# A change to a kernel

A Trainium2 kernel in raw Bass. Each change is traced through the code before it is run; then its result is given, and at the end why.

## The inputs

From the reference program:

~~~python
kernel_name = 'mk_conv_preact_d1_conv_nchw256_r2_ec796a'
_drawn_inputs = setup_inputs
def setup_inputs(seed: int=0):
    np.random.seed(seed)
    _w = jnp.asarray
    def _rec_inputs():
        import jax
        import jax.numpy as jnp
        _gk = jax.random.key(seed)
        x = -0.0002928 + 1 * jax.random.normal(jax.random.fold_in(_gk, 1), (4, 128, 32, 32), jnp.float32)
        return x
    x = _rec_inputs()
    def _L0_conv_setup():
        import jax, jax.numpy as jnp
        import numpy as np
        THRESHOLD = 10.0
        K = 24
        EPS = 1e-09
        BN_EPS = 1e-05
        key = jax.random.key(seed)
        k0, k1, k2, k3 = jax.random.split(key, 4)
        B, C, H, W = (4, 128, 32, 32)
        x = jax.random.normal(k0, (B, C, H, W), jnp.float32)
        fc_w = jax.random.normal(k1, (C, C), jnp.float32) * (1.0 / np.sqrt(C))
        fc_b = jax.random.normal(k2, (C,), jnp.float32) * 0.01
        dist_w = jax.random.normal(k3, (32, C), jnp.float32) * (1.0 / np.sqrt(C))
        bn_gamma = jnp.ones((C,), jnp.float32)
        bn_beta = jnp.zeros((C,), jnp.float32)
        return {'x': x, 'fc_w': fc_w, 'fc_b': fc_b, 'dist_w': dist_w, 'bn_gamma': bn_gamma, 'bn_beta': bn_beta}
    _L0_conv_all = _L0_conv_setup()
    _L0_conv_in = {k: v for k, v in _L0_conv_all.items() if k in ('fc_w', 'fc_b', 'dist_w', 'bn_gamma', 'bn_beta')}
    del _L0_conv_all
    return {'x': x, 'L0_conv_fc_w': _L0_conv_in['fc_w'], 'L0_conv_fc_b': _L0_conv_in['fc_b'], 'L0_conv_dist_w': _L0_conv_in['dist_w'], 'L0_conv_bn_gamma': _L0_conv_in['bn_gamma'], 'L0_conv_bn_beta': _L0_conv_in['bn_beta']}
def setup_inputs(seed=0):
    import zlib
    import numpy as np
    out = dict(_drawn_inputs(seed))
    spreads = {'L0_conv_bn_gamma': (1.0, 0.2), 'L0_conv_bn_beta': (0.0, 0.1)}
    factors = {}
    for name, (base, spread) in spreads.items():
        noise = np.random.default_rng([zlib.crc32(name.encode()), seed]).standard_normal(out[name].shape)
        drawn = base * np.exp(spread * noise) if base else spread * noise
        out[name] = jnp.asarray(drawn.astype(out[name].dtype))
    for name, factor in factors.items():
        out[name] = (out[name] * factor).astype(out[name].dtype)
    return out
~~~

## The kernel

This version passes the check below. Parts that the changes do not touch are left out, as marked.

~~~python
from contextlib import ExitStack
import concourse.bass as bass
from concourse import mybir
from concourse.alu_op_type import AluOpType as ALU
import numpy as np
ACT = mybir.ActivationFunctionType
AX = mybir.AxisListType
F32 = mybir.dt.float32
BF16 = mybir.dt.bfloat16
I32 = mybir.dt.int32
P = 128
B, C, N, E = 4, 128, 1024, 32
TILES = N // P
ALL = B * TILES
HALF = N // 2
TH = TILES // 2
# ... lines 17 to 19 left out
CHUNKS = N // CHUNK
GROUP = 4
GN_EPS, BN_EPS, DEG_EPS = 1e-5, 1e-5, 1e-9
assert GN_EPS == BN_EPS
KEYS = 8
HS = TILES
SIGNS = 3
THRS = 4
FLAGS = 4
# ... lines 29 to 36 stand in the diff
ROWS = E + 2
SECOND = P // 2
LAST_IN = -float(np.nextafter(np.float32(100), np.float32(200))) / 2
FIRST_OUT = -float(np.nextafter(np.float32(-2 * LAST_IN), np.float32(200))) / 2
FULL = N - 2 * NEAREST
UNDER = P * FULL - 0.5
# ... lines 43 to 48 left out
C_GROUP, C_IDENT, C_SQ, C_LR = 0, P, 2 * P, 3 * P
C_ONE = C_LR + 4
C_END = C_ONE + 1
def constants():
# ... lines 53 to 56 left out
    for row in (0, SECOND):
        for copy in (0, SECOND):
            c[row:row + E, C_SQ + copy + E:C_SQ + copy + E + 2] = -0.5
        c[row:row + E, C_LR] = c[row:row + E, C_LR + 2] = 1.0
        c[row + E, C_LR + 1] = c[row + E + 1, C_LR] = 1.0
        c[row + E, C_LR + 2] = c[row + E + 1, C_LR + 3] = 1.0
    return c
def halves():
    return [(h, slice(h * HALF, (h + 1) * HALF)) for h in range(2)]
def build(nc, x, fc_wT, fc_b, dist_wide, gamma, beta, const, norm_rows, inv_rows, out):
    ctx = ExitStack()
    with ctx:
        def sb(name, shape, dt=F32):
            return ctx.enter_context(nc.sbuf_tensor(name, shape, dt))
# ... lines 71 to 74 left out
        x_sb = sb("x_sb", [P, B, N])
        xn = sb("xn", [P, B, N])
        y = xn
        cst = sb("cst", [P, C_END])
        wT = sb("wT", [P, C])
        dW = sb("dW", [P, P])
        gb = sb("gb", [P, 2])
        bias = sb("bias", [P, 1])
        ident_b = sb("ident_b", [P, P], BF16)
        gn_stats = sb("gn_stats", [P, B, 2, 6])
        gn_mv = sb("gn_mv", [P, B, 2])
        gn_dm = sb("gn_dm", [P, B])
        gn_q = sb("gn_q", [P, B])
        gn_nm = sb("gn_nm", [P, B])
        gn_sd = sb("gn_sd", [P, B])
        gn_rs = sb("gn_rs", [P, B])
# ... lines 91 to 99 stand in the diff
        x32 = sb("x32", [P, N])
        xr32 = sb("xr32", [P, N])
        xp = sb("xp", [P, XBUFS, TILES, PIECES * C + 1], BF16)
        key = sb("key", [P, KEYS, N])
        cand = sb("cand", [P, 2, CHUNKS, 8])
        cwork = sb("cwork", [P, 2, CHUNKS * 8])
# ... lines 106 to 109 left out
        work = sb("work", [P, N])
        sign = sb("sign", [P, SIGNS, N], BF16)
        H = sb("H", [P, HS, N], BF16)
        HT = sb("HT", [P, 2, TILES, N], BF16)
# ... lines 114 to 117 left out
        t32 = sb("t32", [P, N])
        tr32 = sb("tr32", [P, N])
        tp = sb("tp", [P, 2, PIECES, N], BF16)
        dvb = sb("dvb", [P, 2, N])
        prod = sb("prod", [P, 2, HALF])
        bn_st = sb("bn_st", [P, B * 2 + 1, 6])
        bn_mv = sb("bn_mv", [P, 2])
        centre = sb("centre", [P, 2])
        bn_s = sb("bn_s", [P, 4])
        pg = ps("pg", [P, 2, HALF])
# ... lines 128 to 135 stand in the diff
                 "bn_affine silu_done summed filler_set").split()
        s = {n: sem("s_" + n) for n in names}
        ht_in = [sem(f"s_ht_in{t}") for t in range(TILES)]
        def x_cols(b, t, q, wide=C):
            at = q * C + (q > 0)
            return xp[:, b % XBUFS, t, at:at + wide]
        T_GROUPS = [[(0, 3), (3, 1)], [(4, 2), (6, 2)]]
        def flag_at(k):
            row = k % FLAGS * (P // FLAGS)
            return misc[row:row + 1, 0:1]
        def least_at(k):
            row = k % FLAGS * (P // FLAGS)
            return least[row:row + 1, 0:1]
# ... lines 149 to 151 left out
        def pairs_of_step(b, t):
            got = []
            k = b * TILES + t + AHEAD
            if k < ALL:
                got.append(("key", k // TILES, k % TILES))
            if (B - 1, 0) in X_STEPS.get(b * TILES + t, []):
                got.append(("x", B - 1, 0))
            return got
        pair = {f: p for p, f in enumerate(first_pairs + [f for b in range(B) for t in range(TILES)
                                                           for f in pairs_of_step(b, t)])}
        po_pair = {("emb", 0): 0, ("x", 0): 1, ("emb", 1): 2, ("x", 1): 3, ("emb", 2): 4, ("x", 2): 5, ("emb", 3): 6}
        def x_bank(b, h):
# ... lines 164 to 173 stand in the diff
            return [(0, HALF), (HALF, 3 * HALF // 2), (3 * HALF // 2, N)] if b == B - 1 else [(0, HALF), (HALF, N)]
        def out_bank(b, i):
            a, z = parts(b)[i]
            return (pt if b == B - 1 else po)[:, i, 0:z - a]
        SILUS = [(b, a, z) for b in range(B) for a, z in ([(0, HALF), (HALF, N)] if b == 0 else
                                                          parts(b) if b == B - 1 else [(0, N)])]
        SUMS = [(b, a, z) for b in range(B) for a, z in parts(b)]
        def silus_before(b, z):
            return 1 + [sb == b and sa < z <= sz for sb, sa, sz in SILUS].index(True)
        @block.sync
        def _(sp):
            sp.dma_start(x_sb[:, 0, 0:HALF], x[0, :, 0:HALF]).then_inc(s["x_in0"], 16)
            sp.dma_start(cst[:, :], const).then_inc(s["const_in"], 16)
            sp.wait_ge(s["x_in0"], 32)
# ... lines 188 to 199 stand in the diff
                sp.wait_ge(s["rdv_ready"], b + 1)
                sp.dma_start(inv_rows[b, :].rearrange("(t p) -> p t", p=P), rdv[:, b, :],
                             allow_slow_non_contiguous=True).then_inc(s["rdv_out"], 16)
            def inverse_in(b):
                if b > 1:
                    sp.wait_ge(s["o_used"], 2 * (b - 1))
                sp.wait_ge(s["rdv_out"], 16 * (b + 1))
                sp.dma_start(dvb[:, b % 2, :], inv_rows[b:b + 1, :].to_broadcast([P, N])).then_inc(s["dvb_in"], 16)
            def transpose(b, t):
                k = b * TILES + t
                if t == 0 and b > 1:
                    sp.wait_ge(s["o_ready"], 2 * (b - 1))
                sp.wait_ge(s["h_ready"], k + 1)
                sp.dma_start_transpose(HT[:, b % 2, :, t * P:(t + 1) * P], H[:, k % HS, :])\
# ... lines 214 to 218 left out
            for b in range(B):
                for t in range(TILES):
# ... lines 221 to 223 left out
                    for step, image in EMB_STEPS.items():
                        if image > 1 and b * TILES + t == step + 2 - LAG:
                            norms_out(image)
                        if image > 1 and b * TILES + t == step + 3 - LAG:
# ... lines 228 to 230 left out
            for i, (b, a, z) in enumerate(SUMS):
                sp.wait_ge(s["summed"], i + 1)
                sp.dma_start(out[b, :, a:z], y[:, b, a:z]).then_inc(s["out_done"], 16)
            sp.wait_ge(s["out_done"], 16 * len(SUMS))
        @block.tensor
        def _(pe):
            ident = cst[:, C_IDENT:C_IDENT + P]
            group = cst[:, C_GROUP:C_GROUP + P]
            sqsum = cst[:, C_SQ:C_SQ + P]
            def group_means(k, a, z):
                pe.wait_ge(s["gstat"], k + 1)
                pe.matmul(g_sums[k][:, 0:z - a], group, gn_mv[:, a:z, 0], start=True, stop=True).then_inc(s["gmean"], 1)
            def group_variances(k, a, z):
                pe.wait_ge(s["gdm"], k + 1)
                pe.matmul(g_sums[k][:, B:B + z - a], group, gn_q[:, a:z], start=True, stop=True).then_inc(s["gvar"], 1)
            def bank_free(p, h):
                if p > 0:
                    pe.wait_ge(s["drained"], 2 * (p - 1) + h + 1)
            def po_free(item, h):
                if po_pair[item] > 0:
                    pe.wait_ge(s["po_drained"], 2 * (po_pair[item] - 1) + h + 1)
            def embed(b):
# ... lines 253 to 270 stand in the diff
                if ("x", b) in po_pair:
                    po_free(("x", b), h)
                else:
                    bank_free(pair["x", b, 0], h)
                for i in range(TH):
                    n = h * HALF + i * P
                    mm = pe.matmul(x_bank(b, h)[:, i * C:(i + 1) * C], xn[:, b, n:n + P], wT[:, :], start=True, stop=True,
                                   skip_group_check=True)
# ... lines 279 to 301 stand in the diff
                if k >= FLAGS:
                    pe.wait_ge(s["flag_read"], k - FLAGS + 1)
                pe.matmul(flag_at(k), low[:, k % THRS:k % THRS + 1], cst[:, C_ONE:C_ONE + 1], start=True,
                          stop=True).then_inc(s["flagged"], 1)
            def scatter(k):
                b, t = divmod(k, TILES)
                if t == 0:
                    pe.wait_ge(s["x_lo"], 2 * (b + 1))
                    if b == 0:
                        pe.wait_ge(s["ones_cols"], 1)
                        pe.wait_ge(s["gsd"], 3)
# ... lines 313 to 315 left out
                for j in range(TILES):
                    lhs = H[:, k % HS, j * P:(j + 1) * P]
                    at = j % T_BLOCKS * (C + 1)
                    for q in range(PIECES):
                        wide = C + 1 if q == 0 else C
                        mm = pe.matmul(pt[:, j // T_BLOCKS, at:at + wide], lhs, x_cols(b, t, q, wide),
                                       start=(t == 0 and j % T_BLOCKS == 0 and q == 0),
                                       stop=(t == TILES - 1 and q == PIECES - 1), skip_group_check=True)
                mm.then_inc(s["h_used"], 1)
# ... lines 325 to 330 left out
            def gather(b, n):
                for i in range(gathered[b], gathered[b] + n):
# ... lines 333 to 337 left out
                    if q == 0 and j == 0 and b == 0:
                        pe.wait_ge(s["po_drained"], 2 * po_pair["emb", B - 1] + part + 1)
                    if q == 0 and j == 0 and 0 < b < B - 1:
                        pe.wait_ge(s["o_used"], 2 * (b - 1) + part + 1)
                    if part == 0 and j % TH == 0:
                        pe.wait_ge(s[("t_hi", "t_mid", "t_lo")[q]], 2 * b + j // TH + 1)
                    mm = pe.matmul(out_bank(b, part), tp[:, b % 2, q, j * C:(j + 1) * C],
                                   HT[:, b % 2, j, a:z], start=(j == 0 and q == 0),
                                   stop=(j == TILES - 1 and q == PIECES - 1), skip_group_check=True)
                    if q == PIECES - 1 and j == TILES - 1:
                        mm.then_inc(s["o_ready"], 1)
                gathered[b] += n
            def spread_inverse(b):
                pe.wait_ge(s["rdv_ready"], b + 1)
                for h in range(2):
                    pe.wait_ge(s["drained"], 2 * (len(pair) - 1) + h + 1)
                    for i in range(TH):
                        t = h * TH + i
                        mm = pe.matmul(pg[:, h, i * P:(i + 1) * P], rdv[:, b, t:t + 1].to_broadcast([P, P]), ident,
                                       start=True, stop=True, skip_group_check=True)
                    mm.then_inc(s["spread"], 1)
            def keep_busy(n):
                for i in range(n):
                    pe.matmul(pt[:, 1, :], filler[:, 0:P], filler[:, :], start=True, stop=True,
                              skip_group_check=True)
            pe.wait_ge(s["filler_set"], 1)
            keep_busy(12)
            pe.wait_ge(s["const_in"], 16)
# ... lines 366 to 378 left out
                fill_x(0, h)
            fill_key(0, 3)
            group_means(2, 2, B)
            keep_busy(3)
            for b in range(B):
# ... lines 384 to 395 stand in the diff
                        embed(EMB_STEPS[k])
                    if k - 1 in EMB_STEPS:
                        norms(EMB_STEPS[k - 1])
                    for bb, h in X_STEPS.get(k, []):
                        fill_x(bb, h)
# ... lines 401 to 404 left out
                    if (b, t) in GATHER:
                        gather(*GATHER[b, t])
                    if k < LAG:
                        keep_busy(3)
            flag(ALL - 1)
            scatter(ALL - 2)
            scatter(ALL - 1)
# ... lines 412 to 414 left out
        def _(act):
            act.dma_start(x_sb[:, 0, HALF:N], x[0, :, HALF:N]).then_inc(s["x_in0"], 16)
            act.dma_start(dW[:, :], dist_wide).then_inc(s["d_in"], 16)
            act.dma_start(wT[:, :], fc_wT).then_inc(s["w_in"], 16)
            act.dma_start(bias[:, :], fc_b).then_inc(s["w_in"], 16)
            act.dma_start(gb[:, 0:1], gamma).then_inc(s["w_in"], 16)
            act.dma_start(gb[:, 1:2], beta).then_inc(s["w_in"], 16)
            act.wait_ge(s["setup"], 1)
            act.activation(warm[:, :], eps_col[:, :], ACT.Sqrt)
            def group_sd(k, a, z):
# ... lines 425 to 458 stand in the diff
                if ("x", b) in po_pair:
                    act.wait_ge(s["po_filled"], 2 * po_pair["x", b] + h + 1)
                else:
                    act.wait_ge(s["filled"], 2 * pair["x", b, 0] + h + 1)
                if b > 0:
                    act.wait_ge(s["x_lo"], 2 * (b - 1) + h + 1)
                if b >= XBUFS:
                    act.wait_ge(s["h_used"], TILES * (b - XBUFS + 1))
                act.activation(x32[:, cols], x_bank(b, h), ACT.Copy).then_inc(s["x_hi"], 1)
                act.wait_ge(s["x_hi"], 4 * b + 2 * h + 1)
                act.sem_inc(s["po_drained" if ("x", b) in po_pair else "drained"], 1)
                act.activation(x_cols(b, slice(h * TH, (h + 1) * TH), 0),
                               x32[:, cols].rearrange("p (t c) -> p t c", c=C), ACT.Copy).then_inc(s["x_hi"], 1)
            def drain_key(b, t):
                p = pair["key", b, t]
                k = b * TILES + t
                for h, cols in halves():
                    act.wait_ge(s["filled"], 2 * p + h + 1)
                    if h == 0 and k >= KEYS:
                        act.wait_ge(s["key_used"], k - KEYS + 1)
                    act.activation(key[:, k % KEYS, cols], pg[:, h, :], ACT.Copy).then_inc(s["drained"], 1)
            def mark(k):
# ... lines 481 to 484 left out
                act.activation(sign[:, k % SIGNS, :], key[:, k % KEYS, :], ACT.Sign, scale=-KEY_SCALE,
                               bias=thr[:, k % THRS:k % THRS + 1], accum_out=cs[:, b, t:t + 1]).then_inc(s["signed"], 1)
            def t_high(b):
                for h, cols in halves():
# ... lines 489 to 491 left out
                    act.activation(tp[:, b % 2, 0, cols], t32[:, cols], ACT.Copy).then_inc(s["t_hi"], 1)
            def t_middle(b):
                for h, cols in halves():
                    act.wait_ge(s["t_res"], 2 * b + h + 1)
                    act.activation(tp[:, b % 2, 1, cols], tr32[:, cols], ACT.Copy).then_inc(s["t_mid"], 1)
            def spread_copy(b):
                for h, cols in halves():
                    act.wait_ge(s["spread"], h + 1)
# ... lines 500 to 510 stand in the diff
            drain_key(0, 3)
            for b in range(B):
                for t in range(TILES):
                    k = b * TILES + t
                    if k > 0:
                        mark(k - 1)
                    if k == 2:
# ... lines 518 to 526 stand in the diff
                    if k in EMB_STEPS:
                        squares(EMB_STEPS[k])
                    if k - 1 in EMB_STEPS:
                        operands(EMB_STEPS[k - 1], 0)
                    for bb, h in X_STEPS.get(k, []):
                        drain_x(bb, h)
            mark(ALL - 1)
# ... lines 534 to 537 left out
            act.activation(bn_s[:, 0:1], bn_mv[:, 1:2], ACT.Sqrt, bias=eps_col[:, :]).then_inc(s["bn_sd"], 1)
            act.wait_ge(s["bn_affine"], 2)
            for b, a, z in SILUS:
                act.activation(y[:, b, a:z], y[:, b, a:z], ACT.Silu, scale=bn_s[:, 2:3],
                               bias=bn_s[:, 3:4]).then_inc(s["silu_done"], 1)
        @block.gpsimd
        def _(pool):
            pool.memset(filler[:, :], 1.0).then_inc(s["filler_set"], 1)
            pool.memset(eps_col[:, :], GN_EPS).then_inc(s["setup"], 1)
            def normalise(b):
                pool.tensor_scalar(xn[:, b, :], x_sb[:, b, :], gn_nm[:, b:b + 1], gn_rs[:, b:b + 1],
                                   ALU.add, ALU.mult).then_inc(s["xn_ready"], 1)
            def x_tiles(a, h):
# ... lines 551 to 562 stand in the diff
            def t_residual(b):
                for h, cols in halves():
                    pool.wait_ge(s["t_hi"], 2 * b + h + 1)
                    pool.tensor_tensor(tr32[:, cols], t32[:, cols], tp[:, b % 2, 0, cols], ALU.subtract)\
                        .then_inc(s["t_res"], 1)
            def t_low(b):
                for h, cols in halves():
                    pool.wait_ge(s["t_mid"], 2 * b + h + 1)
                    pool.tensor_tensor(tp[:, b % 2, 2, cols], tr32[:, cols], tp[:, b % 2, 1, cols], ALU.subtract)\
                        .then_inc(s["t_lo"], 1)
            def residual(b, h):
                pool.wait_ge(s["o_used"], 2 * b + h + 1)
                pool.tensor_tensor(y[:, b, h * HALF:(h + 1) * HALF], prod[:, h, :], xn[:, b, h * HALF:(h + 1) * HALF],
                                   ALU.add).then_inc(s["y_ready"], 1)
            def adjacency(k):
# ... lines 578 to 581 left out
                pool.tensor_scalar(low[:, k % THRS:k % THRS + 1], cs[:, b, t:t + 1], float(FULL), -float(N), ALU.min,
# ... lines 583 to 586 left out
                pool.tensor_scalar(H[:, k % HS, :], sign[:, k % SIGNS, :], -1.0, -0.5, ALU.add, ALU.mult)\
                    .then_inc(s["clipped"], 1)
            def self_noise(b):
                pool.wait_ge(s["norm_in"], 16 * (b + 1))
                if b > 0:
                    pool.wait_ge(s["noise_made"], 3 * b)
                pool.tensor_scalar(vast[:, :], nsq[:, b, :], -SELF_MOST / SELF_NOISE, LOWEST, ALU.is_lt, ALU.mult)\
                    .then_inc(s["noise_made"], 1)
                pool.tensor_scalar(noise[:, b, :], nsq[:, b, :], SELF_NOISE, HIGHEST, ALU.mult, ALU.min)\
                    .then_inc(s["noise_made"], 1)
                pool.wait_ge(s["noise_made"], 3 * b + 2)
                pool.tensor_tensor(noise[:, b, :], noise[:, b, :], vast[:, :], ALU.add).then_inc(s["noise_made"], 1)
            self_noise(0)
# ... lines 600 to 606 stand in the diff
                for t in range(TILES):
# ... lines 608 to 636 stand in the diff
        @block.vector
        def _(dve):
            chain = [0]
            def signal(ins):
                chain[0] += 1
                ins.then_inc(s["step"], 1)
# ... lines 643 to 645 left out
            def group_stats(a, z):
                for b in range(a, z):
                    for h in range(2):
                        ins = dve.bn_stats(gn_stats[:, b, h, :], x_sb[:, b, h * HALF:(h + 1) * HALF])
                return signal(ins)
            def group_moments(a, z):
                for b in range(a, z):
                    ins = dve.bn_aggr(gn_mv[:, b, :], gn_stats[:, b, :, :])
                ins.then_inc(s["gstat"], 1)
            def group_scale(k, a, z):
                dve.wait_ge(s["gmean"], k + 1)
                moved = signal(dve.tensor_tensor(gn_dm[:, a:z], gn_mv[:, a:z, 0], g_sums[k][:, 0:z - a], ALU.subtract))
                signal(dve.tensor_scalar(gn_nm[:, a:z], g_sums[k][:, 0:z - a], -1.0, None, ALU.mult))
                dve.wait_ge(s["step"], moved)
                for b in range(a, z):
                    ins = dve.scalar_tensor_tensor(gn_q[:, b:b + 1], gn_dm[:, b:b + 1], gn_dm[:, b:b + 1],
                                                   gn_mv[:, b:b + 1, 1], ALU.mult, ALU.add)
                ins.then_inc(s["gdm"], 1)
            def group_inverse(k, a, z):
                dve.wait_ge(s["gsd"], k + 1)
                dve.reciprocal(gn_rs[:, a:z], gn_sd[:, a:z]).then_inc(s["gscale"], 1)
            def candidates(k, chunks):
                if 0 in chunks:
                    dve.wait_ge(s["drained"], 2 * pair["key", k // TILES, k % TILES] + (1 if k == 0 else 2))
                for c in chunks:
                    if k == 0 and c == CHUNKS // 2:
                        dve.wait_ge(s["drained"], 2 * pair["key", 0, 0] + 2)
# ... lines 673 to 675 left out
            def limit(k):
                b, t = divmod(k, TILES)
                def ahead(first, end):
                    if k + 1 < ALL:
                        candidates(k + 1, range(first, end))
                src = cand[:, k % 2, :, :].rearrange("p c e -> p (c e)")
                dve.wait_ge(s["step"], chain[0])
                for r in range(3):
                    found = signal(dve.max(top[:, r, :], src))
                    ahead(4 * r, 4 * r + 2)
                    dve.wait_ge(s["step"], found)
                    if r < 2:
                        dst = cwork[:, r, :]
                        replaced = signal(dve.match_replace(dst, top[:, r, :], src, 2 * FIRST_OUT))
                        ahead(4 * r + 2, 4 * r + 4)
                        dve.wait_ge(s["step"], replaced)
                        src = dst
                if t == 0:
# ... lines 694 to 701 stand in the diff
                dve.tensor_copy(least_at(k), flag_at(k)).then_inc(s["flag_read"], 1)
            def release(k):
                dve.wait_ge(s["flag_read"], k + 1)
                dve.wait_ge(s["clipped"], k + 1)
                under = dve.value_load(least_at(k).bitcast(I32))
# ... lines 707 to 710 left out
                dve.sem_inc(s["h_ready"], 1)
                dve.sem_inc(s["key_used"], 1)
            def pick(k):
# ... lines 714 to 721 left out
                src = keyc
                for r in range(3):
                    then(dve.max(top[:, r, :], src))
                    then(dve.match_replace(work[:, :], top[:, r, :], src, FIRST_OUT))
                    src = work[:, :]
# ... lines 727 to 729 left out
                then(dve.tensor_reduce(picked[:, :], H[:, k % HS, :], AX.X, ALU.add))
                then(dve.tensor_scalar(cs[:, b, t:t + 1], picked[:, :], -2.0, float(N), ALU.mult, ALU.add))
                dve.sem_clear(s["slow_step"])
            def scale_t(b):
# ... lines 734 to 737 left out
                for js, banks, n in ((slice(0, full * T_BLOCKS), slice(0, full), T_BLOCKS),
                                     (slice(full * T_BLOCKS, TILES), slice(full, T_BANKS), TILES - full * T_BLOCKS)):
                    cols = pt[:, banks, C:n * (C + 1):C + 1]
                    ins = dve.tensor_scalar(rde[:, js].rearrange("p (a n) -> p a n", n=n), cols, DEG_EPS, None, ALU.max)
                link(ins)
                link(dve.reciprocal(rde[:, :], rde[:, :]))
                for h, groups in enumerate(T_GROUPS):
                    for j, n in groups:
                        blocks = pt[:, j // T_BLOCKS, j % T_BLOCKS * (C + 1):(j % T_BLOCKS + n) * (C + 1)]
                        ins = dve.tensor_tensor(t32[:, j * C:(j + n) * C].rearrange("p (j c) -> p j c", c=C),
                                                blocks.rearrange("p (j c) -> p j c", c=C + 1)[:, :, 0:C],
                                                rde[:, j:j + n].unsqueeze(2).to_broadcast([P, n, C]), ALU.mult)
                    ins.then_inc(s["t_scaled"], 1)
            def split_last_t(b):
                for h, cols in halves():
                    dve.wait_ge(s["t_hi"], 2 * b + h + 1)
                    dve.tensor_tensor(tr32[:, cols], t32[:, cols], tp[:, b % 2, 0, cols], ALU.subtract)\
                        .then_inc(s["t_res"], 1)
                for h, cols in halves():
                    dve.wait_ge(s["t_mid"], 2 * b + h + 1)
                    dve.tensor_tensor(tp[:, b % 2, 2, cols], tr32[:, cols], tp[:, b % 2, 1, cols], ALU.subtract)\
                        .then_inc(s["t_lo"], 1)
            def invert_dv(b):
                link(dve.tensor_scalar(rdv[:, b, :], cs[:, b, :], -0.5, N / 2, ALU.mult, ALU.add))
                link(dve.tensor_scalar(rdv[:, b, :], rdv[:, b, :], DEG_EPS, None, ALU.max))
                dve.reciprocal(rdv[:, b, :], rdv[:, b, :]).then_inc(s["rdv_ready"], 1)
            def out_part(b, i):
                a, z = parts(b)[i]
                dve.wait_ge(s["o_ready"], 2 * b + i + 1)
                if b > 0:
                    dve.wait_ge(s["y_ready"], 2 * (b - 1) + a // HALF + 1)
                if b < B - 1:
                    dve.wait_ge(s["dvb_in"], 16 * (b + 1))
                else:
                    dve.wait_ge(s["dvb_made"], a // HALF + 1)
                dve.tensor_tensor(prod[:, a // HALF, a % HALF:a % HALF + z - a],
                                  out_bank(b, i), dvb[:, b % 2, a:z], ALU.mult)\
                    .then_inc(s["o_used"], 1)
            def y_stats(b, h):
                dve.wait_ge(s["y_ready"], 2 * b + h + 1)
                return dve.bn_stats(bn_st[:, 2 * b + h, :], y[:, b, h * HALF:(h + 1) * HALF])
            dve.memset(xp[:, :, :, C:C + 1], 1.0).then_inc(s["ones_cols"], 1)
            dve.wait_ge(s["x_in0"], 32)
# ... lines 781 to 783 left out
            group_inverse(0, 0, 1)
            dve.wait_ge(s["gscale"], 1)
            for h, cols in halves():
                dve.tensor_scalar(xn[:, 0, cols], x_sb[:, 0, cols], gn_nm[:, 0:1], gn_rs[:, 0:1], ALU.add, ALU.mult)\
                    .then_inc(s["xn0_ready"], 1)
# ... lines 789 to 802 stand in the diff
            group_inverse(1, 1, 2)
            candidates(0, range(CHUNKS))
            dve.wait_ge(s["step"], group_stats(3, B))
            group_moments(2, B)
            for b in range(B):
                for t in range(TILES):
                    k = b * TILES + t
# ... lines 810 to 831 stand in the diff
            invert_dv(B - 1)
# ... lines 833 to 841 stand in the diff
                link(dve.tensor_tensor(y[:, B - 1, a:z], prod[:, a // HALF, a % HALF:a % HALF + z - a],
                                       xn[:, B - 1, a:z], ALU.add))
                ins = dve.bn_stats(bn_st[:, 2 * (B - 1) + i, :], y[:, B - 1, a:z])
            link(ins)
            dve.bn_aggr(bn_mv[:, :], bn_st[:, :, :]).then_inc(s["stats_done"], 1)
            dve.wait_ge(s["w_in"], 16 * 4)
            dve.wait_ge(s["stats_done"], 1)
            link(dve.tensor_tensor(centre[:, 0:1], bn_mv[:, 0:1], bias[:, :], ALU.add))
            link(dve.tensor_tensor(centre[:, 1:2], bias[:, :], centre[:, 0:1], ALU.subtract))
            link(dve.tensor_tensor(centre[:, 0:1], centre[:, 1:2], gb[:, 0:1], ALU.mult))
            dve.wait_ge(s["bn_sd"], 1)
            link(dve.reciprocal(bn_s[:, 1:2], bn_s[:, 0:1]))
            dve.tensor_tensor(bn_s[:, 2:3], bn_s[:, 1:2], gb[:, 0:1], ALU.mult).then_inc(s["bn_affine"], 1)
            dve.scalar_tensor_tensor(bn_s[:, 3:4], centre[:, 0:1], bn_s[:, 1:2], gb[:, 1:2], ALU.mult, ALU.add)\
                .then_inc(s["bn_affine"], 1)
            for b, a, z in SUMS:
                dve.wait_ge(s["silu_done"], silus_before(b, z))
                dve.tensor_tensor(y[:, b, a:z], y[:, b, a:z], x_sb[:, b, a:z], ALU.add).then_inc(s["summed"], 1)
def kernel(x, L0_conv_fc_w, L0_conv_fc_b, L0_conv_dist_w, L0_conv_bn_gamma, L0_conv_bn_beta):
# ... lines 861 to 863 left out
    dist_wide[:, 0:E] = np.transpose(L0_conv_dist_w)
    dist_wide[:, SECOND:SECOND + E] = np.transpose(L0_conv_dist_w)
    arrays = {
        "x": np.ascontiguousarray(x).reshape(B, C, N),
# ... lines 868 to 877 left out
    out = nc.dram_tensor("out", (B, C, N), F32, kind="ExternalOutput").ap()
    norm_rows = nc.dram_tensor("norm_rows", (B, N), F32, kind="Internal").ap()
    inv_rows = nc.dram_tensor("inv_rows", (B, N), F32, kind="Internal").ap()
    build(nc, *args, norm_rows, inv_rows, out)
    r = run_bass_kernel_spmd(nc, [arrays], core_ids=[0])
    return r.results[0]["out"].reshape(B, C, 32, 32)
~~~

## The check

Each version is built for the chip and then run in the instruction-level simulator with its race detector on. The run must end, and the outputs must be finite and agree with the reference within bounds. A version can fail by a data race, a semaphore race, a deadlock, NaN or inf, wrong values, a read of memory that it has not written, or a refusal by the build. The simulator fills memory that was never written with NaN and refuses most reads of bytes that still belong to an earlier tile. The race detector takes semaphore waits and drains, with what follows from them, as order. Queue order serves between TensorE's matmuls and transposes, except in the row-tile case below; on another engine it does not order a compute instruction's write after an earlier compute instruction's read, whatever the distance. It also counts as data races, when nothing orders them, two engines on one PSUM bank and 32-partition quadrant, reads included; two matmuls from different row tiles of one tiling mode into one bank and quadrant; and two Pool instructions in which different Q7 cores both read or both write the same 16 partitions, the cores being counted from each operand's start partition. A wait on an engine's compute instruction covers its earlier compute instructions. Most reads of SBUF or PSUM bytes last written under another tensor's name are refused, padding included.

## Change 1, to the kernel above

~~~diff
--- before.py
+++ after.py
@@ -29,8 +29,10 @@
 XBUFS = 3
 LAG = 3
 AHEAD = 4
-T_STEP = LAG + 1
+SCALE_STEP = {1: LAG, 2: LAG, 3: LAG}
 EMB_STEPS = {0: 1, 5: 2, 10: 3}
+X_MIDDLE = {1: (0, 1), 4: (1, 0), 5: (1, 1), 9: (2, 0), 10: (2, 1), 19: (3, 0), 24: (3, 1)}
+X_LOW = {2: (0, 1), 5: (1, 0), 6: (1, 1), 10: (2, 0), 11: (2, 1), 23: (3, 0), 25: (3, 1)}
 X_STEPS = {3: [(1, 0)], 4: [(1, 1)], 8: [(2, 0)], 9: [(2, 1)], 18: [(3, 0), (3, 1)]}
 T_BLOCKS = HALF // (C + 1)
 T_BANKS = -(-TILES // T_BLOCKS)
@@ -91,9 +93,9 @@
         eps_col = sb("eps_col", [P, 1])
         warm = sb("warm", [P, 1])
         filler = sb("filler", [P, HALF], BF16)
-        esq = sb("esq", [P, N])
+        esq = sb("esq", [P, HALF])
         left = sb("left", [P, 2, N])
-        right = sb("right", [P, 2, N])
+        right = sb("right", [P, 2, HALF])
         nsq = sb("nsq", [P, B, TILES])
         vast = sb("vast", [P, TILES])
         noise = sb("noise", [P, B, TILES])
@@ -128,8 +130,8 @@
         pt = ps("pt", [P, T_BANKS, HALF])
         po = ps("po", [P, 2, HALF])
         misc = ps("misc", [P, HALF])
-        names = ("const_in d_in w_in x_in0 x_in1 x_in23 out_done setup ones_cols gstat gmean gdm gvar l_first gsd gscale "
-                 "xn0_ready xn_ready filled drained po_filled po_drained e_sq n_filled l0_made l_made r_made norm_out norm_in "
+        names = ("const_in d_in w_in x_in0 x_in1 x_in23 out_done setup ones_cols gstat gmean gdm gvar gsd gscale "
+                 "xn0_ready xn_ready filled drained po_filled po_drained e_sq n_filled l_made r_made norm_out norm_in "
                  "x_hi x_res x_mid "
                  "x_lo limited signed lowered flagged flag_read clipped noise_made key_used h_ready h_used t_scaled t_hi t_res "
                  "t_mid t_lo rdv_ready rdv_out dvb_in spread dvb_made o_ready o_used y_ready step slow_step stats_done bn_sd "
@@ -164,10 +166,12 @@
             return (po if ("x", b) in po_pair else pg)[:, h, :]
         GATHER = {}
         for b in range(1, B):
-            for t in range(T_STEP, TILES):
-                GATHER[b, t] = (b - 1, (12, 14, 14, 8)[t - T_STEP] if b == B - 1 else 8)
-            if b + 1 < B:
-                GATHER[b + 1, 0] = GATHER[b + 1, 1] = (b - 1, 8)
+            first = SCALE_STEP[b] + (1 if b == B - 1 else 2)
+            for t in range(first, TILES):
+                GATHER[b, t] = (b - 1, (12, 14, 14, 8)[t - first] if b == B - 1 else 10)
+            for t in range(2 if b + 1 == B - 1 else 3):
+                if b + 1 < B:
+                    GATHER[b + 1, t] = (b - 1, 9 if b + 1 == B - 1 else 6)
         RELEASE = {k: [k - LAG] if k >= LAG else [] for k in range(ALL)}
         RELEASE.update({ALL - 3: [ALL - 6, ALL - 5], ALL - 2: [ALL - 4, ALL - 3], ALL - 1: [ALL - 2], ALL: [ALL - 1]})
         def parts(b):
@@ -188,12 +192,11 @@
             sp.dma_start(x_sb[:, 1, :], x[1]).then_inc(s["x_in1"], 16)
             sp.dma_start(x_sb[:, 2:B, :], x[2:B].rearrange("b c n -> c b n")).then_inc(s["x_in23"], 16)
             def norms_out(b):
-                sp.wait_ge(s["r_made"], 2 * (b + 1))
-                for row, cols in [(0, slice(0, HALF)), (SECOND, slice(HALF, N))] if b == 0 else [(0, slice(0, N))]:
-                    sp.dma_start(norm_rows[b:b + 1, cols], right[row + E:row + E + 1, b % 2, cols])\
-                        .then_inc(s["norm_out"], 16)
+                sp.wait_ge(s["r_made"], b + 1)
+                sp.dma_start(norm_rows[b, :].rearrange("(h n) -> h n", h=2),
+                             right[E:SECOND + E + 1:SECOND, b % 2, :]).then_inc(s["norm_out"], 16)
             def norms_in(b):
-                sp.wait_ge(s["norm_out"], 16 * (b + 2))
+                sp.wait_ge(s["norm_out"], 16 * (b + 1))
                 sp.dma_start(nsq[:, b, :], norm_rows[b, :].rearrange("(t p) -> p t", p=P),
                              allow_slow_non_contiguous=True).then_inc(s["norm_in"], 16)
             def inverse_out(b):
@@ -253,18 +256,24 @@
                 pe.wait_ge(s["d_in"], 16)
                 if b > 0:
                     pe.wait_ge(s["xn_ready"], b)
-                for h, cols in halves():
-                    if b == 0:
-                        pe.wait_ge(s["xn0_ready"], h + 1)
+                else:
+                    pe.wait_ge(s["xn0_ready"], 2)
+                for h in range(2):
                     po_free(("emb", b), h)
-                    pe.matmul(po[:, h, :], dW[:, :], xn[:, b, cols], start=True, stop=False,
-                              skip_group_check=True).then_inc(s["po_filled"], 1)
+                    for row, half in ((0, h), (SECOND, 1 - h)):
+                        rows = slice(row, row + SECOND)
+                        mm = pe.matmul(po[rows, h, :], dW[:, rows], xn[:, b, half * HALF:(half + 1) * HALF], start=True,
+                                       stop=False, skip_group_check=True)
+                    mm.then_inc(s["po_filled"], 1)
             def norms(b):
-                for h, cols in halves():
-                    rows = slice(h * SECOND, h * SECOND + E) if b > 0 else slice(0, SECOND)
-                    pe.wait_ge(s["e_sq"], 2 * b + h + 1)
-                    pe.matmul(po[:, h, :], sqsum[rows, :], esq[rows, cols], start=False, stop=True,
-                              skip_group_check=True).then_inc(s["n_filled"], 1)
+                pe.wait_ge(s["e_sq"], b + 1)
+                for h in range(2):
+                    for row, half in ((0, h), (SECOND, 1 - h)):
+                        rows = slice(row, row + SECOND)
+                        src = slice(half * SECOND, half * SECOND + E)
+                        mm = pe.matmul(po[rows, h, :], sqsum[src, rows], esq[src, :], start=False, stop=True,
+                                       skip_group_check=True)
+                    mm.then_inc(s["n_filled"], 1)
             def fill_x(b, h):
                 if b == 0:
                     pe.wait_ge(s["w_in"], 16 * 4)
@@ -279,23 +288,17 @@
                 mm.then_inc(s["po_filled" if ("x", b) in po_pair else "filled"], 1)
             def fill_key(b, t):
                 p = pair["key", b, t]
+                if t == 0:
+                    pe.wait_ge(s["r_made"], b + 1)
                 for h, cols in halves():
                     if t == 0:
-                        pe.wait_ge(s["r_made"], 2 * b + h + 1)
-                    if b == 0:
-                        if (t, h) == (0, 0):
-                            pe.wait_ge(s["l_first"], 1)
-                        if (t, h) == (0, 1):
-                            pe.wait_ge(s["l0_made"], 1)
-                        if (t, h) == (1, 0):
-                            pe.wait_ge(s["l0_made"], 2)
-                        if (t, h) == (TH, 0):
-                            pe.wait_ge(s["l0_made"], 3)
-                    elif t % TH == 0 and h == 0:
-                        pe.wait_ge(s["l_made"], 2 * (b - 1) + t // TH + 1)
+                        pe.wait_ge(s["l_made"], 2 * b + h + 1)
+                    elif t == TH and h == 0:
+                        pe.wait_ge(s["l_made"], 2 * b + 2)
                     bank_free(p, h)
                     rows = slice(h * SECOND, (h + 1) * SECOND)
-                    pe.matmul(pg[:, h, :], left[rows, b % 2, t * P:(t + 1) * P], right[rows, b % 2, cols],
+                    at = (t * P + h * HALF) % N
+                    pe.matmul(pg[:, h, :], left[rows, b % 2, at:at + P], right[rows, b % 2, :],
                               start=True, stop=True).then_inc(s["filled"], 1)
             def flag(k):
                 pe.wait_ge(s["lowered"], k + 1)
@@ -384,12 +387,12 @@
                 for t in range(TILES):
                     k = b * TILES + t
                     settled = RELEASE[k - 1] if k > 0 else []
-                    if b > 0 and t == LAG:
+                    if b > 0 and t == SCALE_STEP[b]:
                         for kk in settled:
                             scatter(kk)
                     if k + AHEAD < ALL:
                         fill_key((k + AHEAD) // TILES, (k + AHEAD) % TILES)
-                    if not (b > 0 and t == LAG):
+                    if not (b > 0 and t == SCALE_STEP[b]):
                         for kk in settled:
                             scatter(kk)
                     if k in EMB_STEPS:
@@ -425,34 +428,24 @@
                 act.wait_ge(s["gvar"], k + 1)
                 act.activation(gn_sd[:, a:z], g_sums[k][:, B:B + z - a], ACT.Sqrt, bias=eps_col[:, :]).then_inc(s["gsd"], 1)
             def squares(b):
-                for h, cols in halves():
-                    act.wait_ge(s["po_filled"], 2 * po_pair["emb", b] + h + 1)
-                    act.activation(esq[:, cols], po[:, h, :], ACT.Square).then_inc(s["e_sq"], 1)
-            def copy_left(b, rows, a, z):
-                return act.activation(left[rows, b % 2, a:z], po[rows, a // HALF, a % HALF:a % HALF + z - a],
-                                      ACT.Identity, scale=cst[rows, C_LR:C_LR + 1], bias=cst[rows, C_LR + 1:C_LR + 2])
-            def first_operands():
-                act.wait_ge(s["n_filled"], 1)
-                copy_left(0, slice(SECOND, P), 0, HALF).then_inc(s["l0_made"], 1)
-                act.wait_ge(s["l_first"], 1)
-                copy_left(0, slice(0, SECOND), P, HALF).then_inc(s["l0_made"], 1)
-            def first_operands_end():
-                act.wait_ge(s["n_filled"], 2)
-                act.wait_ge(s["r_made"], 2)
-                copy_left(0, slice(0, P), HALF, N).then_inc(s["l0_made"], 1)
-                for h in range(2):
-                    act.wait_ge(s["l0_made"], 2 + h)
-                    act.sem_inc(s["po_drained"], 1)
+                act.wait_ge(s["po_filled"], 2 * po_pair["emb", b] + 1)
+                act.activation(esq[:, :], po[:, 0, :], ACT.Square).then_inc(s["e_sq"], 1)
+            def copy_left(b, h):
+                act.wait_ge(s["n_filled"], 2 * b + h + 1)
+                act.activation(left[:, b % 2, h * HALF:(h + 1) * HALF], po[:, h, :], ACT.Identity,
+                               scale=cst[:, C_LR:C_LR + 1], bias=cst[:, C_LR + 1:C_LR + 2]).then_inc(s["l_made"], 1)
+            def copy_right(b):
+                if b > 1:
+                    act.wait_ge(s["norm_out"], 16 * (b - 1))
+                act.activation(right[:, b % 2, :], po[:, 0, :], ACT.Identity, scale=cst[:, C_LR + 2:C_LR + 3],
+                               bias=cst[:, C_LR + 3:C_LR + 4]).then_inc(s["r_made"], 1)
             def operands(b, h):
-                cols = slice(h * HALF, (h + 1) * HALF)
-                act.wait_ge(s["n_filled"], 2 * b + h + 1)
-                if b > 1:
-                    act.wait_ge(s["norm_out"], 16 * b)
-                copy_left(b, slice(0, P), h * HALF, (h + 1) * HALF).then_inc(s["l_made"], 1)
-                act.activation(right[:, b % 2, cols], po[:, h, :], ACT.Identity, scale=cst[:, C_LR + 2:C_LR + 3],
-                               bias=cst[:, C_LR + 3:C_LR + 4]).then_inc(s["r_made"], 1)
-                act.wait_ge(s["l_made"], 2 * (b - 1) + h + 1)
-                act.wait_ge(s["r_made"], 2 * b + h + 1)
+                copy_left(b, h)
+                if h == 0:
+                    if b > 0:
+                        copy_right(b)
+                    act.wait_ge(s["r_made"], b + 1)
+                act.wait_ge(s["l_made"], 2 * b + h + 1)
                 act.sem_inc(s["po_drained"], 1)
             def drain_x(b, h):
                 cols = slice(h * HALF, (h + 1) * HALF)
@@ -500,11 +493,11 @@
                     act.activation(dvb[:, b % 2, cols], pg[:, h, :], ACT.Copy).then_inc(s["dvb_made"], 1)
             group_sd(0, 0, 1)
             squares(0)
-            first_operands()
+            for h in range(2):
+                operands(0, h)
             drain_key(0, 0)
             group_sd(1, 1, 2)
             drain_key(0, 1)
-            first_operands_end()
             drain_key(0, 2)
             for h in range(2):
                 drain_x(0, h)
@@ -518,9 +511,9 @@
                         group_sd(2, 2, B)
                     if k - 2 in EMB_STEPS:
                         operands(EMB_STEPS[k - 2], 1)
-                    if b > 0 and t == T_STEP:
+                    if b > 0 and t == SCALE_STEP[b] + 1:
                         t_high(b - 1)
-                    if b > 0 and t == T_STEP + 1:
+                    if b > 0 and t == SCALE_STEP[b] + 2:
                         t_middle(b - 1)
                     if k + AHEAD < ALL:
                         drain_key((k + AHEAD) // TILES, (k + AHEAD) % TILES)
@@ -551,12 +544,13 @@
                 return a[:, h * HALF:(h + 1) * HALF].rearrange("p (t c) -> p t c", c=C)
             def x_piece(b, h, q):
                 return x_cols(b, slice(h * TH, (h + 1) * TH), q)
-            def x_pieces(b, h):
+            def x_middle(b, h):
                 pool.wait_ge(s["x_hi"], 4 * b + 2 * h + 2)
                 pool.tensor_tensor(x_tiles(xr32, h), x_tiles(x32, h), x_piece(b, h, 0), ALU.subtract)\
                     .then_inc(s["x_res"], 1)
                 pool.wait_ge(s["x_res"], 2 * b + h + 1)
                 pool.tensor_copy(x_piece(b, h, 1), x_tiles(xr32, h)).then_inc(s["x_mid"], 1)
+            def x_low(b, h):
                 pool.wait_ge(s["x_mid"], 2 * b + h + 1)
                 pool.tensor_tensor(x_piece(b, h, 2), x_tiles(xr32, h), x_piece(b, h, 1), ALU.subtract)\
                     .then_inc(s["x_lo"], 1)
@@ -600,7 +594,8 @@
             pool.wait_ge(s["gscale"], 2)
             pool.wait_ge(s["x_in1"], 16)
             normalise(1)
-            x_pieces(0, 0)
+            x_middle(0, 0)
+            x_low(0, 0)
             pool.wait_ge(s["const_in"], 16)
             pool.tensor_copy(ident_b[:, :], cst[:, C_IDENT:C_IDENT + P]).then_inc(s["setup"], 1)
             for b in range(B):
@@ -608,29 +603,26 @@
                     k = b * TILES + t
                     if k > 0:
                         adjacency(k - 1)
-                    if k == 1:
-                        x_pieces(0, 1)
-                    if k == 3:
+                    if k in X_MIDDLE:
+                        x_middle(*X_MIDDLE[k])
+                    if k in X_LOW:
+                        x_low(*X_LOW[k])
+                    if k == 4:
                         pool.wait_ge(s["gscale"], 3)
                         pool.wait_ge(s["x_in23"], 16)
                         normalise(2)
-                    if k == 4:
+                    if k == 7:
                         normalise(3)
                     if t == TILES - 2 and b + 1 < B:
                         self_noise(b + 1)
-                    for i, (bb, h) in enumerate(X_STEPS.get(k - 1, [])):
-                        if i == 0:
-                            x_pieces(bb, h)
-                    if b == B - 2 and t == TILES - 1:
-                        x_pieces(B - 1, 1)
-                    if b > 0 and t == T_STEP:
+                    if b > 0 and t == SCALE_STEP[b] + 1:
                         t_residual(b - 1)
-                    if b > 0 and t == T_STEP + 1:
+                    if b > 0 and t == SCALE_STEP[b] + 2:
                         t_low(b - 1)
-                    if b > 1 and t == 2:
-                        residual(b - 2, 0)
-                    if b > 1 and t == T_STEP + 2:
-                        residual(b - 2, 1)
+                    if b == 2 and t >= TILES - 2:
+                        residual(0, t - TILES + 2)
+                    if b == 3 and t in (LAG, LAG + 3):
+                        residual(1, (t - LAG) // 3)
             adjacency(ALL - 1)
             for h in range(2):
                 residual(B - 2, h)
@@ -694,8 +686,13 @@
                     dve.wait_ge(s["noise_made"], 3 * (b + 1))
                 dve.tensor_scalar(thr[:, k % THRS:k % THRS + 1], top[:, 2, 7:8], LAST_IN, noise[:, b, t:t + 1],
                                   ALU.max, ALU.min).then_inc(s["limited"], 1)
+                if k == ALL - 1:
+                    for h in range(2):
+                        y_stats(0, h)
                 for kk in RELEASE[k]:
                     read_flag(kk)
+                if k == ALL - 1:
+                    out_part(B - 2, 0)
                 ahead(10, CHUNKS)
             def read_flag(k):
                 dve.wait_ge(s["flagged"], k + 1)
@@ -789,14 +786,9 @@
             dve.wait_ge(s["x_in1"], 16)
             dve.wait_ge(s["step"], group_stats(1, 2))
             group_moments(1, 2)
-            for h, cols in halves():
-                rows = slice(h * SECOND, (h + 1) * SECOND)
-                dve.wait_ge(s["n_filled"], h + 1)
-                dve.tensor_scalar(right[rows, 0, cols], po[rows, h, :], cst[rows, C_LR + 2:C_LR + 3],
-                                  cst[rows, C_LR + 3:C_LR + 4], ALU.mult, ALU.add).then_inc(s["r_made"], 1)
-                if h == 0:
-                    dve.tensor_scalar(left[rows, 0, 0:P], po[rows, h, 0:P], cst[rows, C_LR:C_LR + 1],
-                                      cst[rows, C_LR + 1:C_LR + 2], ALU.mult, ALU.add).then_inc(s["l_first"], 1)
+            dve.wait_ge(s["n_filled"], 1)
+            dve.tensor_scalar(right[:, 0, :], po[:, 0, :], cst[:, C_LR + 2:C_LR + 3], cst[:, C_LR + 3:C_LR + 4],
+                              ALU.mult, ALU.add).then_inc(s["r_made"], 1)
             group_scale(1, 1, 2)
             dve.wait_ge(s["x_in23"], 16)
             group_stats(2, 3)
@@ -810,22 +802,18 @@
                     limit(k)
                     if k == 0:
                         group_scale(2, 2, B)
-                    if k == 2:
+                    if k == 3:
                         group_inverse(2, 2, B)
                     for kk in RELEASE[k]:
                         release(kk)
-                    if b > 1 and t == 1:
+                    if b > 0 and t == SCALE_STEP[b] - 1:
+                        invert_dv(b - 1)
+                    if b > 1 and t == 2:
                         out_part(b - 2, 0)
-                    if b > 1 and t == 2:
+                    if b > 1 and t == 3:
                         out_part(b - 2, 1)
-                    if b > 0 and t == LAG - 1:
-                        invert_dv(b - 1)
-                    if b > 0 and t == LAG:
+                    if b > 0 and t == SCALE_STEP[b]:
                         scale_t(b - 1)
-            out_part(B - 2, 0)
-            for h in range(2):
-                y_stats(0, h)
-            y_stats(1, 0)
             for k in RELEASE[ALL]:
                 read_flag(k)
                 release(k)
@@ -833,9 +821,9 @@
             out_part(B - 2, 1)
             scale_t(B - 1)
             split_last_t(B - 1)
-            y_stats(1, 1)
-            for h in range(2):
-                y_stats(B - 2, h)
+            for b in range(1, B - 1):
+                for h in range(2):
+                    y_stats(b, h)
             for i, (a, z) in enumerate(parts(B - 1)):
                 out_part(B - 1, i)
                 dve.wait_ge(s["o_used"], 2 * (B - 1) + i + 1)
~~~

### Trace

1. Hunks in order.
 - Constants: `T_STEP` becomes `SCALE_STEP`, with new `X_MIDDLE` and `X_LOW`.
 - `esq` and `right` shrink to HALF columns.
 - Semaphores `l_first` and `l0_made` go.
 - `GATHER` is re-split.
 - SP: `norms_out` becomes one DMA, and `norms_in` counts 16 per image.
 - PE: `embed` and `norms` write 64-partition column tiles of `po`; `fill_key` indexes `left` by `at`; the scatter position follows `SCALE_STEP`.
 - ACT: `squares` reads only bank `po[:,0]`; `first_operands` and `first_operands_end` go, and `operands(0, h)` is used instead.
 - Pool: `x_pieces` is split in two, and residuals move.
 - DVE: `y_stats`, `out_part` and `invert_dv` move; the first `right` is written from all 128 partitions of `po[:, 0, :]`, and the first-block `left` write goes.

2. `GATHER` totals. An image needs 2 parts x 8 tiles x 3 pieces = 48 matmuls, taking PIECES as 3 from the pieces 0, 1, 2 in use. Image 0: first = 5, so steps 5, 6, 7 give 30, then three of 6 make 48. Image 1: 30, then two of 9 make 48. Image 2: first = 4, and 12+14+14+8 = 48. All counts are whole.

3. `embed` layout. For h=0, `po[0:64,0]` receives half 0 and `po[64:128,0]` half 1; for h=1 they are swapped. Each matmul has K=128, M=64, with output start 0 or 64. The two `start=True` matmuls touch different quadrants, so neither clears the other's written bits (the Trainium skill's PSUM page: clearing is by bank and written quadrant).

4. `norms`. `src = slice(half * SECOND, half * SECOND + E)` is K=32 at partition 0 or 64. `esq` rows 0:32 hold the squares of half 0 and rows 64:96 those of half 1, since it is the square of bank 0. For h=0 the outputs are tile (0,0) and tile (64,64); for h=1, tile (64,0) and tile (0,64). Do two row tiles meet in one bank and quadrant? Within each bank the two matmuls go to disjoint quadrants. The accumulation in bank 1 follows a K=128 embed of the same queue; it uses all rows, hence a different tiling mode, not two row tiles of one mode. `sqsum` has -0.5 in all four blocks, so the sums land in rows E and E+1 of each half.

5. Key operands. `left` rows 64:128, columns 512:1024, come from bank 1, which holds half 0 there. With h=1, `at = (t*P + 512) % N`: t=0 gives 512, t=3 gives 896, t=4 gives 0, which is bank 0 holding half 1. `right[64:128]` holds half 1. The values agree. Waits: t=0 takes `l_made` 2b+1 and 2b+2, and t=4 takes 2b+2; the increments are two per image. Balanced.

6. Norm rows. The `right` slice takes partitions 32 and 96, both holding the row with scale 1.0, half 0 and half 1. `norm_out` now gains 16 per image; `norms_in` waits for 16(b+1). In `copy_right` for b=2, the wait for 16 covers image 0's read of that slot. Is PE's read of the old slot covered too? For image 3, ACT drains key 15 at k=11 before `operands(3,0)`; that drain waits on `filled`.

7. First image, removed blocks. The old code had DVE reading `po[rows, 0]` of partitions 0:64, with ACT's `copy_left(0, slice(SECOND, P), 0, HALF)` on 64:128. ACT then waited for `l_first` before touching 0:64 of bank 0, and for `r_made` 2 before bank 1. These waits kept the two engines apart by quadrant or by order. They are gone, so the new order has to be looked at.
   - ACT: `operands(0, 0)` calls `copy_left(0, 0)` first: `act.wait_ge(s["n_filled"], 2 * b + h + 1)`, which is n_filled >= 1, then `act.activation(left[:, b % 2, ...], po[:, h, :], ...)`, that is, a read of `po[:, 0, :]` on all four quadrants. Only afterwards comes `act.wait_ge(s["r_made"], b + 1)`.
   - DVE: `dve.wait_ge(s["n_filled"], 1)`, then `dve.tensor_scalar(right[:, 0, :], po[:, 0, :], ...)`, again a read of `po[:, 0, :]` on all four quadrants.

8. Is there another edge between those two reads? DVE's preceding waits are `x_in1` and `step`; neither comes from `l_made`. ACT's preceding work includes `group_sd(0, 0, 1)`, `squares(0)` and the `n_filled` wait. `squares(0)` is ordered before `norms` by `e_sq`, but the copy comes later. ACT's `r_made` wait lies after its own read, and DVE never waits on `l_made`. Both reads are released by the same increment of `n_filled`. The skill's PSUM page says reads against reads by ScalarE and VectorE on one bank and quadrant collide, and the check counts this as a data race. Nothing closes it.

9. Later images: `copy_left` and `copy_right` are both on ACT, so no second engine reads `po[:, 0]`. PE's next use of bank 0 waits on `po_drained`, raised after `r_made` and `l_made`.

10. Pool pieces. x(1,1) is drained by ACT at k=4 and waits for `x_lo` 2, made at Pool k=2. x(2,0) at k=8 waits for 3, made at Pool k=5. Image 3's last low piece is at k=25, and PE needs it for scatter 24, which is later. No cycle appears here.

11. Tail. `out_part(B - 2, 0)` inside `limit(31)` needs `o_ready` 5; gather of image 2 has 12+14+14 = 40 matmuls by k=30. It also needs `y_ready` 3, from `residual(1, 0)` at Pool k=27; that needs `o_used` 3, from DVE at k=26. `y_stats(0, h)` needs `y_ready` 1 and 2, from Pool at k=22 and 23. These are satisfiable.

12. Weighing. Layout, counts and the waits followed hold. The one fault is the unordered pair on `po[:, 0, :]` by ACT and DVE at the very start of image 0; it exists on every schedule, as no path of waits orders it, and it comes before any later step could fail. The forecast is a data race through a PSUM bank conflict.

Verdict before the run: it fails with a data race (chance of passing: 4 in 100).

### Result

The version failed with a data race.

~~~text
PsumBankConflict: PSUM bank conflict (core 0): Activation READ(po) and the earlier DVE READ(po) both use PSUM bank 5, partitions 0-31, and nothing orders them: the earlier instruction is DVE instruction #14 and engine Activation is only synchronized with DVE instructions through #10.
Prior Instruction I-2366 : DVE TensorScalarPtr wait:S[s_n_filled]>=1 out=[dt.float32@right_set:[[1024, 128], [1, 512]]] in=[dt.float32@po_set:[[1024, 128], [1, 512]], dt.float32@cst_set+386:[[389, 128], [1, 1]], dt.float32@cst_set+387:[[389, 128], [1, 1]]] op0=AluOpType.mult reverse0=False op1=AluOpType.add reverse1=False apply_transpose=False is_tensor_scalar_addr=False is_scalar_tensor_tensor=False is_tensor_tensor_scan=False negate_second_output=False  update:S[s_r_made]++1
Current Instruction I-1659 : ACT Activation wait:S[s_n_filled]>=1 out=[dt.float32@left_set:[[2048, 128], [1, 512]]] in=[dt.float32@po_set:[[1024, 128], [1, 512]], dt.float32@cst_set+385:[[389, 128], [1, 1]], dt.float32@cst_set+384:[[389, 128], [1, 1]], 0] func=ActivationFunctionType.Identity  update:S[s_l_made]++1
~~~

## Trying a fix

Steps 7 and 8 found this fault. I-2366 is the DVE `tensor_scalar` into `right[:, 0, :]`, and I-1659 is ACT's `copy_left(0, 0)`; both read bank 5 on `s_n_filled>=1`. ACT needs DVE's `r_made` before its read, instead of only after it.

~~~diff
--- before.py
+++ after.py
@@ -441,4 +441,6 @@
                                bias=cst[:, C_LR + 3:C_LR + 4]).then_inc(s["r_made"], 1)
             def operands(b, h):
+                if b == 0 and h == 0:
+                    act.wait_ge(s["r_made"], 1)
                 copy_left(b, h)
                 if h == 0:
~~~

DVE's read raises `r_made`, so ACT's read of `po[:, 0, :]` now follows it. Bank 1 is read by ACT alone, and later images use ACT for both copies. DVE needs only `x_in1`, its own steps and `n_filled` beforehand, and `squares(0)` precedes the new wait, so no cycle closes. The remaining risk is a second fault hidden by this early one, in the moved residuals, gathers or left-out lines. Chance of passing: 84 in 100.

The patched version passed the check.

The pass confirms that the added `r_made` wait cures the race; the patched version was not run on a chip. A DVE wait for `l_made` 1 would also order them. "Bank 1 is read by ACT alone" holds only here: `out_part` reads it later. "DVE needs only" is false: `group_inverse(0, 0, 1)` waits for `gsd`, raised earlier by ACT.

## Why change 1 failed

The deciding rule, in the check's text and in the Trainium skill's page on PSUM alike, is that two engines on one bank and quadrant conflict, reads included, when nothing keeps their accesses apart in time.

The kernel before the change kept the first pair apart by quadrant: ACT copied `slice(SECOND, P)` while DVE used the lower half. ACT then waited for `l_first` before the lower half.

A chip would be harmed when the reads overlap: that page measured colliding ScalarE and VectorE reads raising `PSUM_COLLISION` and mostly returning wrong data. That overlap was not run here.

The trace in hindsight. Steps 7 and 8 decided it: both reads wait only for the same `n_filled` count, with no wait between them. Step 8's list of DVE's preceding waits, `x_in1` and `step`, is incomplete. DVE also waits for `x_in0`, `gmean`, `gsd` and `gscale`; `gsd` comes from ACT's `group_sd(0, 0, 1)`, which precedes the copy, so it does not order the two reads.

Step 9's claim that no second engine reads `po[:, 0]` for later images is false: DVE's `out_part` reads that bank later, through `out_bank`. It is true only of the operand copies.

Recounted: 30+18 for images 0 and 1 and 12+14+14+8 for image 2 give 48 each; `at` gives 512, 896 and 0 for t = 0, 3 and 4; the `x_lo` values, the `o_ready` value 5 and the `y_ready` values hold.

Step 2 took PIECES as 3, which is set in a left-out line. Step 11's use of 40 matmuls to finish part 0 assumes the gather order, also left out. The patched version keeps the embed layout, the gather split and the moved tail, so its pass shows for the check, not for a chip, that their waits are met.

To carry over. When a change widens PSUM reads from separate partition halves to whole banks, check each pair of engines using one bank and quadrant for a wait before the second access that only the end of the first can satisfy, directly or through other waits. A shared producer semaphore releases both and orders neither.
